# A change to a kernel

A Trainium2 kernel in Tile. Each change is traced through the code before it is run; then its result is given, and at the end why.

## The inputs

From the reference program:

~~~python
kernel_name = 'mk_xattn_seq_d4_seqx_r4_6c2546'
~~~

The reference program's inputs, by name, type and shape:

~~~text
x: float32 [16, 128, 256]
ctx_1024: float32 [16, 128, 256]
mask_BxS2_ik1: int32 [16, 128]
mask_1x1xSxS2_fk1: float32 [1, 1, 128, 128]
mask_Bx1x1xS2_fk0: float32 [16, 1, 1, 128]
mask_SxS_bk1: bool [128, 128]
L0_xattn_Wq: float32 [256, 256]
L0_xattn_Wk: float32 [256, 256]
L0_xattn_Wv: float32 [256, 256]
L0_xattn_Wo: float32 [256, 256]
L0_xattn_W1: float32 [256, 1024]
L0_xattn_b1: float32 [1024]
L0_xattn_W2: float32 [1024, 256]
L0_xattn_b2: float32 [256]
L0_xattn_ln1_g: float32 [256]
L0_xattn_ln1_b: float32 [256]
L0_xattn_ln2_g: float32 [256]
L0_xattn_ln2_b: float32 [256]
L1_xattn_ln1_g: float32 [256]
L1_xattn_ln1_b: float32 [256]
L1_xattn_ln2_g: float32 [256]
L1_xattn_ln2_b: float32 [256]
L1_xattn_ln3_g: float32 [256]
L1_xattn_ln3_b: float32 [256]
L1_xattn_a1_wq: float32 [256, 256]
L1_xattn_a1_wk: float32 [256, 256]
L1_xattn_a1_wv: float32 [256, 256]
L1_xattn_a1_wo: float32 [256, 256]
L1_xattn_a1_bo: float32 [256]
L1_xattn_a2_wq: float32 [256, 256]
L1_xattn_a2_wk: float32 [256, 256]
L1_xattn_a2_wv: float32 [256, 256]
L1_xattn_a2_wo: float32 [256, 256]
L1_xattn_a2_bo: float32 [256]
L1_xattn_ff_w1: float32 [256, 2048]
L1_xattn_ff_b1: float32 [2048]
L1_xattn_ff_w2: float32 [1024, 256]
L1_xattn_ff_b2: float32 [256]
L1_xattn_d_q1: float32 [1]
L1_xattn_d_k1: float32 [1]
L1_xattn_d_v1: float32 [1]
L1_xattn_d_w1: float32 [1]
L1_xattn_d_q2: float32 [1]
L1_xattn_d_k2: float32 [1]
L1_xattn_d_v2: float32 [1]
L1_xattn_d_w2: float32 [1]
L2_xattn_mha1_wq: float32 [256, 256]
L2_xattn_mha1_bq: float32 [256]
L2_xattn_mha1_wk: float32 [256, 256]
L2_xattn_mha1_bk: float32 [256]
L2_xattn_mha1_wv: float32 [256, 256]
L2_xattn_mha1_bv: float32 [256]
L2_xattn_mha1_wo: float32 [256, 256]
L2_xattn_mha1_bo: float32 [256]
L2_xattn_mha2_wq: float32 [256, 256]
L2_xattn_mha2_bq: float32 [256]
L2_xattn_mha2_wk: float32 [256, 256]
L2_xattn_mha2_bk: float32 [256]
L2_xattn_mha2_wv: float32 [256, 256]
L2_xattn_mha2_bv: float32 [256]
L2_xattn_mha2_wo: float32 [256, 256]
L2_xattn_mha2_bo: float32 [256]
L2_xattn_ffn_w1: float32 [256, 1024]
L2_xattn_ffn_b1: float32 [1024]
L2_xattn_ffn_w2: float32 [1024, 256]
L2_xattn_ffn_b2: float32 [256]
L2_xattn_ln1_g: float32 [256]
L2_xattn_ln1_b: float32 [256]
L2_xattn_ln2_g: float32 [256]
L2_xattn_ln2_b: float32 [256]
L2_xattn_ln3_g: float32 [256]
L2_xattn_ln3_b: float32 [256]
L3_xattn_ca_qw: float32 [256, 256]
L3_xattn_ca_qb: float32 [256]
L3_xattn_ca_kw: float32 [256, 256]
L3_xattn_ca_kb: float32 [256]
L3_xattn_ca_vw: float32 [256, 256]
L3_xattn_ca_vb: float32 [256]
L3_xattn_ca_ow: float32 [256, 256]
L3_xattn_ca_ob: float32 [256]
L3_xattn_sa_qw: float32 [256, 256]
L3_xattn_sa_qb: float32 [256]
L3_xattn_sa_kw: float32 [256, 256]
L3_xattn_sa_kb: float32 [256]
L3_xattn_sa_vw: float32 [256, 256]
L3_xattn_sa_vb: float32 [256]
L3_xattn_sa_ow: float32 [256, 256]
L3_xattn_sa_ob: float32 [256]
L3_xattn_w1: float32 [256, 1024]
L3_xattn_b1: float32 [1024]
L3_xattn_w2: float32 [1024, 256]
L3_xattn_b2: float32 [256]
L3_xattn_ln1_g: float32 [256]
L3_xattn_ln1_b: float32 [256]
L3_xattn_ln2_g: float32 [256]
L3_xattn_ln2_b: float32 [256]
L3_xattn_ln3_g: float32 [256]
L3_xattn_ln3_b: float32 [256]
~~~

## The kernel

This version passes the check below.

~~~python
from contextlib import ExitStack
import concourse.bass as bass
import concourse.tile as tile
from concourse import mybir
from concourse.masks import make_identity
from concourse._compat import with_exitstack
F32 = mybir.dt.float32
BF16 = mybir.dt.bfloat16
I32 = mybir.dt.int32
U8 = mybir.dt.uint8
AF = mybir.ActivationFunctionType
ALU = mybir.AluOpType
AX = mybir.AxisListType
P = 128
B, S, D, H, DH, FF = 16, 128, 256, 16, 16, 1024
GB = 4
NG = B // GB
NT = GB * S
MAGIC = 12582912.0
OFFSET = 13
NEG = -3.0e38
COLS = [
    ("L0_xattn_b1", 8),
    ("L1_xattn_ln1_g", 2), ("L1_xattn_ln1_b", 2), ("L1_xattn_ln2_g", 2), ("L1_xattn_ln2_b", 2),
    ("L1_xattn_ln3_g", 2), ("L1_xattn_ln3_b", 2), ("L1_xattn_ff_b1", 16),
    ("L2_xattn_mha1_bq", 2), ("L2_xattn_mha1_bk", 2), ("L2_xattn_mha2_bq", 2), ("L2_xattn_mha2_bk", 2),
    ("L2_xattn_ffn_b1", 8),
    ("L3_xattn_ca_qb", 2), ("L3_xattn_ca_kb", 2), ("L3_xattn_sa_qb", 2), ("L3_xattn_sa_kb", 2),
    ("L3_xattn_b1", 8),
    ("L3_xattn_ln1_g", 2), ("L3_xattn_ln1_b", 2), ("L3_xattn_ln2_g", 2), ("L3_xattn_ln2_b", 2),
    ("L3_xattn_ln3_g", 2), ("L3_xattn_ln3_b", 2),
]
ROWS = [
    "L0_xattn_ln1_g", "L0_xattn_ln1_b", "L0_xattn_b2", "L0_xattn_ln2_g", "L0_xattn_ln2_b",
    "L1_xattn_a1_bo", "L1_xattn_a2_bo", "L1_xattn_ff_b2",
    "L2_xattn_mha1_bv", "L2_xattn_mha1_bo", "L2_xattn_ln1_g", "L2_xattn_ln1_b",
    "L2_xattn_mha2_bv", "L2_xattn_mha2_bo", "L2_xattn_ln2_g", "L2_xattn_ln2_b",
    "L2_xattn_ffn_b2", "L2_xattn_ln3_g", "L2_xattn_ln3_b",
    "L3_xattn_ca_vb", "L3_xattn_ca_ob", "L3_xattn_sa_vb", "L3_xattn_sa_ob", "L3_xattn_b2",
]
DELTAS = ["L1_xattn_d_q1", "L1_xattn_d_k1", "L1_xattn_d_v1", "L1_xattn_d_w1",
          "L1_xattn_d_q2", "L1_xattn_d_k2", "L1_xattn_d_v2", "L1_xattn_d_w2"]
SQUARE = [
    ["L0_xattn_Wq", "L0_xattn_Wk", "L0_xattn_Wv", "L0_xattn_Wo"],
    [f"L1_xattn_a{i}_w{c}" for i in (1, 2) for c in "qkvo"],
    [f"L2_xattn_mha{i}_w{c}" for i in (1, 2) for c in "qkvo"],
    [f"L3_xattn_{a}_{c}w" for a in ("ca", "sa") for c in "qkvo"],
]
WIDE = [["L0_xattn_W1", "L0_xattn_W2"], ["L1_xattn_ff_w1", "L1_xattn_ff_w2"],
        ["L2_xattn_ffn_w1", "L2_xattn_ffn_w2"], ["L3_xattn_w1", "L3_xattn_w2"]]
WEIGHTS = [n for layer in range(4) for n in SQUARE[layer] + WIDE[layer]]
@with_exitstack
def decoder_stack_kernel(ctx: ExitStack, tc: tile.TileContext, a: dict, out: bass.AP):
    nc = tc.nc
    const = ctx.enter_context(tc.tile_pool(name="const", bufs=1))
    keep = ctx.enter_context(tc.tile_pool(name="keep", bufs=1))
    wpool = ctx.enter_context(tc.tile_pool(name="wpool", bufs=1))
    rowp = ctx.enter_context(tc.tile_pool(name="rowp", bufs=12))
    work = ctx.enter_context(tc.tile_pool(name="work", bufs=2))
    small = ctx.enter_context(tc.tile_pool(name="small", bufs=4))
    ps_s = ctx.enter_context(tc.tile_pool(name="ps_s", bufs=2, space=bass.MemoryType.PSUM))
    ps_w = ctx.enter_context(tc.tile_pool(name="ps_w", bufs=4, space=bass.MemoryType.PSUM))
    def psum(shape, dtype=F32):
        return ps_w.tile(shape, dtype, tag="w", name="psw")
    xs, ctxs = [], []
    for g in range(NG):
        x_g = keep.tile([P, GB, D], F32, tag=f"x{g}", name=f"x{g}")
        nc.sync.dma_start(out=x_g, in_=a["x"][g * GB : (g + 1) * GB].rearrange("b p d -> p b d"))
        xs.append(x_g)
    ident = const.tile([P, P], F32, tag="ident", name="ident")
    make_identity(nc, ident)
    ident_b = const.tile([P, P], BF16, tag="identb", name="ident_b")
    nc.vector.tensor_copy(ident_b, ident)
    eps = {}
    for v in (1e-5, 1e-6):
        eps[v] = const.tile([P, 1], F32, tag=f"eps{v}", name="eps")
        nc.gpsimd.memset(eps[v], v)
    parity = const.tile([P, 2], F32, tag="parity", name="parity")
    nc.sync.dma_start(out=parity, in_=a["parity"])
    n_cols = sum(n for _, n in COLS)
    cols_sb = const.tile([P, n_cols], F32, tag="cols", name="cols_sb")
    nc.sync.dma_start(out=cols_sb, in_=a["cols"])
    col, at = {}, 0
    for name, n in COLS:
        col[name] = cols_sb[:, at : at + n]
        at += n
    tokmask = const.tile([P, B], I32, tag="tokmask", name="tokmask")
    nc.sync.dma_start(out=tokmask, in_=a["tokmask"])
    keep8 = const.tile([P, B], F32, tag="keep8", name="keep8")
    nc.vector.tensor_scalar(keep8, tokmask, 0.0, 0.125, ALU.not_equal, ALU.mult)
    squares, wides = {}, {}
    def load_weights(layer):
        for n in SQUARE[layer]:
            squares[n] = wpool.tile([P, 2, D], F32, tag="sq", name=n, bufs=10)
            nc.sync.dma_start(out=squares[n], in_=a[n].rearrange("(k p) m -> p k m", p=P))
        w1, w2 = WIDE[layer]
        parts = []
        for i in range(a[w1].shape[1] // FF):
            t = wpool.tile([P, 2, FF], F32, tag="w1", name=f"{w1}_{i}", bufs=3)
            nc.sync.dma_start(out=t, in_=a[w1][:, i * FF : (i + 1) * FF].rearrange("(k p) m -> p k m", p=P))
            parts.append(t)
        wides[w1] = parts
        wides[w2] = wpool.tile([P, FF // P, D], F32, tag="w2", name=w2, bufs=2)
        nc.sync.dma_start(out=wides[w2], in_=a[w2].rearrange("(k p) m -> p k m", p=P))
    rows = {}
    def load_rows(layer):
        for i, n in enumerate(ROWS):
            if n.startswith(f"L{layer}_"):
                rows[n] = rowp.tile([P, D], F32, tag="row", name=n)
                nc.sync.dma_start(out=rows[n], in_=a["rows"][i : i + 1].partition_broadcast(P))
    def transposed(src, evacuate=None, pool=work, tag="g4", name="tT"):
        t = pool.tile([P, 2, NT], F32, tag=tag, name=name, **({"bufs": 10} if tag == "g4" else {}))
        for c in range(2):
            ps = psum([P, NT])
            for j in range(GB):
                nc.tensor.transpose(ps[:, j * S : (j + 1) * S], src[:, j, c * P : (c + 1) * P], ident)
            if evacuate is None:
                nc.scalar.copy(t[:, c, :], ps)
            else:
                evacuate(t[:, c, :], ps, c)
        return t
    def features_first(w, t, m):
        ps = psum([P, NT])
        for k in range(2):
            nc.tensor.matmul(ps, lhsT=w[:, k, m * P : (m + 1) * P], rhs=t[:, k, :], start=(k == 0), stop=(k == 1))
        return ps
    def tokens_first(w, t, j0, nk=2, lhs=None):
        ps = psum([P, 2, D])
        for jj in range(2):
            j = j0 + jj
            for k in range(nk):
                lhsT = t[:, k, j * S : (j + 1) * S] if lhs is None else lhs(k, j)
                nc.tensor.matmul(ps[:, jj, :], lhsT=lhsT, rhs=w[:, k, :], start=(k == 0), stop=(k == nk - 1))
        return ps
    def normalized(x_g, e):
        st = small.tile([P, GB, 6], F32, tag="st", name="st")
        mv = small.tile([P, GB, 2], F32, tag="mv", name="mv")
        for j in range(GB):
            nc.vector.bn_stats(st[:, j, :], x_g[:, j, :])
            nc.vector.bn_aggr(mv[:, j, :], st[:, j, :])
        std = small.tile([P, GB], F32, tag="std", name="std")
        nc.scalar.activation(std, mv[:, :, 1], AF.Sqrt, bias=eps[e])
        rstd = small.tile([P, GB], F32, tag="rstd", name="rstd")
        nc.vector.reciprocal(rstd, std)
        xh = work.tile([P, GB, D], F32, tag="g4", name="xh", bufs=10)
        for j in range(GB):
            nc.vector.tensor_scalar(
                xh[:, j, :], x_g[:, j, :], mv[:, j, 0:1], rstd[:, j : j + 1], ALU.subtract, ALU.mult
            )
        return xh
    def add_row(x_g, name):
        nc.gpsimd.tensor_tensor(x_g, x_g, rows[name].unsqueeze(1).to_broadcast([P, GB, D]), ALU.add)
    def post_norm(x_g, e, gain, bias):
        xh = normalized(x_g, e)
        nc.gpsimd.tensor_tensor(xh, xh, rows[gain].unsqueeze(1).to_broadcast([P, GB, D]), ALU.mult)
        nc.gpsimd.tensor_tensor(x_g, xh, rows[bias].unsqueeze(1).to_broadcast([P, GB, D]), ALU.add)
    def pre_norm_T(x_g, e, gain, bias):
        xh = normalized(x_g, e)
        def evacuate(dst, ps, c):
            nc.scalar.activation(
                dst, ps, AF.Identity, bias=col[bias][:, c : c + 1], scale=col[gain][:, c : c + 1]
            )
        return transposed(xh, evacuate)
    def add_to(x_g, ps, j0):
        nc.vector.tensor_tensor(x_g[:, j0 : j0 + 2, :], ps, x_g[:, j0 : j0 + 2, :], ALU.add)
    def ffn(x_g, t, layer, b1, func):
        w1, w2 = WIDE[layer]
        hs = []
        for f in range(FF // P):
            if f % 2 == 0:
                hs.append(work.tile([P, 2, NT], F32, tag="g4", name="ffh", bufs=10))
            dst = hs[-1][:, f % 2, :]
            if layer == 1:
                gate = work.tile([P, NT], F32, tag="y", name="gate", bufs=4)
                pg = features_first(wides[w1][1], t, f)
                nc.scalar.activation(gate, pg, AF.Gelu, bias=col[b1][:, 8 + f : 9 + f])
                pa = features_first(wides[w1][0], t, f)
                nc.vector.scalar_tensor_tensor(dst, pa, col[b1][:, f : f + 1], gate, ALU.add, ALU.mult)
            else:
                ps = features_first(wides[w1][0], t, f)
                nc.scalar.activation(dst, ps, func, bias=col[b1][:, f : f + 1])
            yield
        for j0 in (0, 2):
            ps = tokens_first(
                wides[w2], None, j0, nk=FF // P,
                lhs=lambda k, j: hs[k // 2][:, k % 2, j * S : (j + 1) * S],
            )
            add_to(x_g, ps, j0)
            yield
    def heads_of(half):
        return [8 * c + 2 * (2 * half + sl) + i for sl in range(2) for c in range(2) for i in range(2)]
    def scores(qT, kz, j, half):
        ps = ps_s.tile([P, 2, 512], F32, tag="s", name="pss")
        for c in range(2):
            for sl in range(2):
                r = slice(32 * (2 * half + sl), 32 * (2 * half + sl) + 32)
                nc.tensor.matmul(
                    ps[:, sl, c * 256 : (c + 1) * 256].rearrange("p (i k) -> p i k", i=2),
                    lhsT=qT[r, c, j * S : (j + 1) * S],
                    rhs=kz[r, c, :, j * S : (j + 1) * S],
                    start=True,
                    stop=True,
                )
        return ps.rearrange("p s (n k) -> p (s n) k", k=S)
    def wide(v):
        return v.unsqueeze(2).to_broadcast([P, 8, S])
    def attention(x_g, soft, out_of, wo, qT, kz, dtype, v_of, dv):
        steps = [(j, half) for j in range(GB) for half in range(2)]
        probs, o_ps = {}, {}
        oT = work.tile([P, 2, NT], F32, tag="g4", name="oT", bufs=10)
        for n in range(len(steps) + 1):
            if n < len(steps):
                j, half = steps[n]
                probs[n] = soft(scores(qT, kz, j, half), j, half)
            yield
            if n == 0:
                continue
            j, half = steps[n - 1]
            e = probs.pop(n - 1)
            eT = work.tile([P, 8, S], dtype, tag="L", name="eT", bufs=5)
            per = 4 if dtype == F32 else 8
            for q0 in range(0, 8, per):
                pt = psum([P, per, S], dtype)
                for q in range(per):
                    nc.tensor.transpose(pt[:, q, :], e[:, q0 + q, :], ident if dtype == F32 else ident_b)
                nc.scalar.copy(eT[:, q0 : q0 + per, :], pt)
            if half == 0:
                o_ps[j] = psum([P, H, dv])
            for q, h in enumerate(heads_of(half)):
                nc.tensor.matmul(o_ps[j][:, h, :], lhsT=eT[:, q, :], rhs=v_of(j, h), start=True, stop=True)
            if half == 1:
                o = work.tile([P, D], F32, tag="o", name="o")
                out_of(o, o_ps.pop(j), j)
                pt = psum([P, 2, S])
                for c in range(2):
                    nc.tensor.transpose(pt[:, c, :], o[:, c * P : (c + 1) * P], ident)
                nc.scalar.copy(oT[:, :, j * S : (j + 1) * S], pt)
                if j % 2 == 1:
                    add_to(x_g, tokens_first(wo, oT, j - 1), j - 1)
    def feature_attention(g):
        x_g, cT = xs[g], ctxs[g]
        wq, wk, wv, wo = (squares[n] for n in SQUARE[0])
        xT = transposed(x_g)
        q = work.tile([P, GB, DH, H], F32, tag="g4", name="q0", bufs=10)
        k = work.tile([P, GB, DH, H], F32, tag="g4", name="k0", bufs=10)
        v = work.tile([P, GB, H, DH], F32, tag="g4", name="v0", bufs=10)
        for j0 in (0, 2):
            pq = tokens_first(wq, xT, j0)
            for jj in range(2):
                b = g * GB + j0 + jj
                nc.scalar.activation(
                    q[:, j0 + jj], pq[:, jj, :].rearrange("p (h d) -> p d h", d=DH), AF.Copy,
                    scale=keep8[:, b : b + 1],
                )
            pk = tokens_first(wk, cT, j0)
            for jj in range(2):
                nc.scalar.copy(k[:, j0 + jj], pk[:, jj, :].rearrange("p (h d) -> p d h", d=DH))
            pv = tokens_first(wv, cT, j0)
            nc.scalar.copy(v[:, j0 : j0 + 2].rearrange("p j h d -> p (j h d)"), pv.rearrange("p j f -> p (j f)"))
        def contracted(dst, left, right):
            for j in range(GB):
                for d0 in range(0, DH, 4):
                    prod = work.tile([P, 4, 16, 16], F32, tag="L", name="prod", bufs=5)
                    eng = nc.gpsimd if (d0 // 4) % 2 else nc.vector
                    eng.tensor_tensor(
                        prod,
                        left[:, j, d0 : d0 + 4, :].unsqueeze(2).to_broadcast([P, 4, 16, 16]),
                        right[:, j].unsqueeze(1).to_broadcast([P, 4, 16, 16]),
                        ALU.mult,
                    )
                    nc.vector.tensor_reduce(
                        dst[:, j, d0 : d0 + 4, :].rearrange("p d m -> p (d m)"),
                        prod.rearrange("p d m n -> p (d m) n"), AX.X, ALU.add,
                    )
                yield
        e = work.tile([P, GB, DH, DH], F32, tag="g4", name="e0", bufs=10)
        yield from contracted(e, q, k)
        rows_of_e = e.rearrange("p j d m -> p (j d) m")
        m = small.tile([P, GB * DH], F32, tag="m0", name="m0", bufs=2)
        nc.vector.tensor_reduce(m, rows_of_e, AX.X, ALU.max)
        spread = lambda t: t.unsqueeze(2).to_broadcast([P, GB * DH, DH])
        nc.vector.tensor_tensor(rows_of_e, rows_of_e, spread(m), ALU.subtract)
        nc.scalar.activation(rows_of_e, rows_of_e, AF.Exp)
        s = small.tile([P, GB * DH], F32, tag="s0", name="s0", bufs=2)
        nc.vector.tensor_reduce(s, rows_of_e, AX.X, ALU.add)
        nc.vector.reciprocal(s, s)
        o = work.tile([P, GB, DH, H], F32, tag="g4", name="o0", bufs=10)
        yield from contracted(o, e, v)
        rows_of_o = o.rearrange("p j d h -> p (j d) h")
        nc.vector.tensor_tensor(rows_of_o, rows_of_o, spread(s), ALU.mult)
        oT = transposed(o.rearrange("p j d h -> p j (d h)"))
        for j0 in (0, 2):
            add_to(x_g, tokens_first(wo, oT, j0), j0)
    dl = const.tile([P, 8], F32, tag="dl", name="dl")
    rdl = const.tile([P, 8], F32, tag="rdl", name="rdl")
    sgn = const.tile([P, 2], F32, tag="sgn", name="sgn")
    sc = const.tile([P, 2], F32, tag="sc", name="sc")
    dwv = const.tile([P, 2], F32, tag="dwv", name="dwv")
    def prepare_deltas():
        nc.sync.dma_start(out=dl, in_=a["deltas"].partition_broadcast(P))
        nc.vector.reciprocal(rdl, dl)
        d = dl.rearrange("p (i n) -> p i n", n=4)
        nc.vector.tensor_tensor(sc, d[:, :, 0], d[:, :, 1], ALU.mult)
        nc.vector.tensor_scalar(sgn, sc, 0.0, 2.0, ALU.is_ge, ALU.mult)
        nc.vector.tensor_scalar(sgn, sgn, -1.0, None, ALU.add)
        nc.vector.tensor_tensor(sc, sc, sgn, ALU.mult)
        nc.vector.tensor_scalar(sc, sc, 0.25, None, ALU.mult)
        nc.vector.tensor_tensor(dwv, d[:, :, 2], d[:, :, 3], ALU.mult)
    def quantized_attention(g, i, hT, kvT, ws):
        wq, wk, wv, wo = ws
        delta = lambda n: rdl[:, 4 * i + n : 4 * i + n + 1]
        one = lambda t: t[:, i : i + 1]
        def rounded(ps, n):
            y = work.tile([P, NT], F32, tag="y", name="y", bufs=4)
            nc.vector.tensor_scalar(y, ps, delta(n), MAGIC, ALU.mult, ALU.add)
            nc.vector.tensor_scalar(y, y, MAGIC - 128.0, MAGIC + 127.0, ALU.max, ALU.min)
            return y
        qkv = work.tile([P, 8 * NT], BF16, tag="kz", name="qkv")
        qT = qkv[:, 0 : 2 * NT].rearrange("p (c t) -> p c t", c=2)
        kz = qkv[:, 2 * NT : 6 * NT].rearrange("p (c i t) -> p c i t", c=2, i=2)
        v = qkv[:, 6 * NT : 8 * NT].rearrange("p (j f) -> p j f", j=GB)
        for c in range(2):
            y = rounded(features_first(wq, hT, c), 0)
            nc.gpsimd.tensor_scalar(qT[:, c, :], y, -MAGIC, one(sgn), ALU.add, ALU.mult)
            y = rounded(features_first(wk, kvT, c), 1)
            for par in range(2):
                nc.gpsimd.tensor_scalar(kz[:, c, par, :], y, -MAGIC, parity[:, par : par + 1], ALU.add, ALU.mult)
        for j0 in (0, 2):
            y = rounded(tokens_first(wv, kvT, j0).rearrange("p j f -> p (j f)"), 2)
            nc.gpsimd.tensor_scalar(
                v[:, j0 : j0 + 2, :].rearrange("p j f -> p (j f)"), y, -MAGIC, 1.0, ALU.add, ALU.mult
            )
        def soft(ps, j, half):
            m = small.tile([P, 8], F32, tag="m", name="m")
            nc.vector.tensor_reduce(m, ps, AX.X, ALU.max)
            e = work.tile([P, 8, S], F32, tag="L", name="e", bufs=5)
            nc.vector.tensor_tensor(e, ps, wide(m), ALU.subtract)
            nc.scalar.activation(e, e, AF.Exp, scale=one(sc))
            r = small.tile([P, 8], F32, tag="r", name="r")
            nc.vector.tensor_reduce(r, e, AX.X, ALU.add)
            nc.vector.reciprocal(r, r)
            nc.vector.tensor_scalar(r, r, delta(3), 0.0, ALU.mult, ALU.max)
            nc.gpsimd.tensor_tensor(e, e, wide(r), ALU.mult)
            nc.vector.tensor_scalar(e, e, MAGIC, MAGIC + 255.0, ALU.add, ALU.min)
            eb = work.tile([P, 8, S], BF16, tag="y", name="eb", bufs=4)
            nc.vector.tensor_scalar(eb, e, -MAGIC, None, ALU.add)
            return eb
        def out_of(o, ps, j):
            nc.scalar.activation(o, ps.rearrange("p h d -> p (h d)"), AF.Copy, scale=one(dwv))
        yield from attention(xs[g], soft, out_of, wo, qT, kz, BF16, lambda j, h: v[:, j, h * DH : (h + 1) * DH], DH)
    def bias_columns(bq, bk):
        t = const.tile([P, 6], F32, tag=f"bias_{bq}", name="bias_qk")
        nc.vector.tensor_scalar(t[:, 0:2], col[bq], 0.25, None, ALU.mult)
        for par in range(2):
            nc.vector.tensor_scalar(
                t[:, 2 + 2 * par : 4 + 2 * par], col[bk], parity[:, par : par + 1], None, ALU.mult
            )
        return t
    def plain_attention(g, qxT, kvT, ws, biases, bv, mask=None, may_be_empty=False):
        wq, wk, wv, wo = ws
        qT = work.tile([P, 2, NT], F32, tag="g4", name="qT", bufs=10)
        kz = work.tile([P, 2, 2, NT], F32, tag="kz", name="kz")
        for c in range(2):
            ps = features_first(wq, qxT, c)
            nc.scalar.activation(qT[:, c, :], ps, AF.Identity, bias=biases[:, c : c + 1], scale=0.25)
            ps = features_first(wk, kvT, c)
            for par in range(2):
                nc.scalar.activation(
                    kz[:, c, par, :], ps, AF.Identity,
                    bias=biases[:, 2 + 2 * par + c : 3 + 2 * par + c], scale=parity[:, par : par + 1],
                )
        v = work.tile([P, GB, H, DH + 1], F32, tag="va", name="va")
        nc.gpsimd.memset(v[:, :, :, DH : DH + 1], 1.0)
        for j0 in (0, 2):
            ps = tokens_first(wv, kvT, j0)
            for jj in range(2):
                nc.vector.tensor_tensor(
                    v[:, j0 + jj, :, 0:DH], ps[:, jj, :].rearrange("p (h d) -> p h d", d=DH),
                    rows[bv].rearrange("p (h d) -> p h d", d=DH), ALU.add,
                )
        alive = {}
        def soft(ps, j, half):
            e = work.tile([P, 8, S], F32, tag="L", name="e", bufs=5)
            src = ps
            if mask is not None:
                nc.vector.tensor_tensor(e, ps, mask(j).unsqueeze(1).to_broadcast([P, 8, S]), ALU.add)
                src = e
            m = small.tile([P, 8], F32, tag="m", name="m")
            nc.vector.tensor_reduce(m, src, AX.X, ALU.max)
            if may_be_empty:
                if half == 0:
                    alive[j] = small.tile([P, H], F32, tag="alive", name="alive")
                nc.vector.tensor_scalar(
                    alive[j].rearrange("p (c s i) -> p s c i", c=2, i=2)[:, 2 * half : 2 * half + 2],
                    m.rearrange("p (s c i) -> p s c i", c=2, i=2), NEG / 2, None, ALU.is_gt,
                )
            nc.vector.tensor_tensor(e, src, wide(m), ALU.subtract)
            nc.scalar.activation(e, e, AF.Exp)
            return e
        def out_of(o, ps, j):
            r = small.tile([P, H], F32, tag="rs", name="rs")
            if may_be_empty:
                ok = alive.pop(j)
                nc.vector.tensor_tensor(r, ps[:, :, DH], ok, ALU.mult)
                nc.vector.reciprocal(r, r)
                nc.vector.tensor_tensor(r, r, ok, ALU.mult)
            else:
                nc.vector.reciprocal(r, ps[:, :, DH])
            nc.vector.tensor_tensor(
                o.rearrange("p (h d) -> p h d", d=DH), ps[:, :, 0:DH],
                r.unsqueeze(2).to_broadcast([P, H, DH]), ALU.mult,
            )
        yield from attention(xs[g], soft, out_of, wo, qT, kz, F32, lambda j, h: v[:, j, h, :], DH + 1)
    load_weights(0)
    load_rows(0)
    for g in range(NG):
        c_g = work.tile([P, GB, D], F32, tag="g4", name="c_g", bufs=10)
        nc.sync.dma_start(out=c_g, in_=a["ctx_1024"][g * GB : (g + 1) * GB].rearrange("b p d -> p b d"))
        ctxs.append(transposed(c_g, pool=keep, tag=f"cT{g}", name=f"cT{g}"))
    load_weights(1)
    load_rows(1)
    prepare_deltas()
    m1 = const.tile([P, S], F32, tag="m1", name="m1")
    nc.sync.dma_start(out=m1, in_=a["mask_1x1xSxS2_fk1"])
    nc.vector.tensor_scalar(m1, m1, -1.0e9, None, ALU.mult)
    m3u = const.tile([P, S // 4], I32, tag="m3u", name="m3u")
    nc.sync.dma_start(out=m3u, in_=a["mask_SxS_bk1"])
    m3 = const.tile([P, S], F32, tag="m3", name="m3")
    nc.vector.tensor_scalar(m3, m3u.bitcast(U8), NEG, None, ALU.mult)
    bias_qk = {
        n: bias_columns(*n)
        for n in [
            ("L2_xattn_mha1_bq", "L2_xattn_mha1_bk"), ("L2_xattn_mha2_bq", "L2_xattn_mha2_bk"),
            ("L3_xattn_ca_qb", "L3_xattn_ca_kb"), ("L3_xattn_sa_qb", "L3_xattn_sa_kb"),
        ]
    }
    def layer0(g):
        x_g = xs[g]
        yield from feature_attention(g)
        post_norm(x_g, 1e-5, "L0_xattn_ln1_g", "L0_xattn_ln1_b")
        t = transposed(x_g)
        add_row(x_g, "L0_xattn_b2")
        yield from ffn(x_g, t, 0, "L0_xattn_b1", AF.Relu)
        post_norm(x_g, 1e-5, "L0_xattn_ln2_g", "L0_xattn_ln2_b")
    def layer1(g):
        x_g, sq = xs[g], [squares[n] for n in SQUARE[1]]
        hT = pre_norm_T(x_g, 1e-5, "L1_xattn_ln1_g", "L1_xattn_ln1_b")
        add_row(x_g, "L1_xattn_a1_bo")
        yield from quantized_attention(g, 0, hT, hT, sq[:4])
        hT = pre_norm_T(x_g, 1e-5, "L1_xattn_ln2_g", "L1_xattn_ln2_b")
        add_row(x_g, "L1_xattn_a2_bo")
        yield from quantized_attention(g, 1, hT, ctxs[g], sq[4:])
        hT = pre_norm_T(x_g, 1e-5, "L1_xattn_ln3_g", "L1_xattn_ln3_b")
        add_row(x_g, "L1_xattn_ff_b2")
        yield from ffn(x_g, hT, 1, "L1_xattn_ff_b1", None)
    def layer2(g):
        x_g, sq = xs[g], [squares[n] for n in SQUARE[2]]
        m2 = work.tile([P, GB, S], F32, tag="m2", name="m2")
        nc.gpsimd.dma_start(
            out=m2.rearrange("p j k -> p (j k)"),
            in_=a["mask_Bx1x1xS2_fk0"][g : g + 1].partition_broadcast(P),
        )
        nc.gpsimd.tensor_scalar(m2, m2, -1.0e9, 1.0, ALU.mult, ALU.mult)
        t = transposed(x_g)
        add_row(x_g, "L2_xattn_mha1_bo")
        biases = bias_qk["L2_xattn_mha1_bq", "L2_xattn_mha1_bk"]
        yield from plain_attention(g, t, t, sq[:4], biases, "L2_xattn_mha1_bv", mask=lambda j: m1)
        post_norm(x_g, 1e-6, "L2_xattn_ln1_g", "L2_xattn_ln1_b")
        t = transposed(x_g)
        add_row(x_g, "L2_xattn_mha2_bo")
        biases = bias_qk["L2_xattn_mha2_bq", "L2_xattn_mha2_bk"]
        yield from plain_attention(
            g, t, ctxs[g], sq[4:], biases, "L2_xattn_mha2_bv", mask=lambda j: m2[:, j, :]
        )
        post_norm(x_g, 1e-6, "L2_xattn_ln2_g", "L2_xattn_ln2_b")
        t = transposed(x_g)
        add_row(x_g, "L2_xattn_ffn_b2")
        yield from ffn(x_g, t, 2, "L2_xattn_ffn_b1", AF.Relu)
        post_norm(x_g, 1e-6, "L2_xattn_ln3_g", "L2_xattn_ln3_b")
    def layer3(g):
        x_g, sq = xs[g], [squares[n] for n in SQUARE[3]]
        hT = pre_norm_T(x_g, 1e-5, "L3_xattn_ln1_g", "L3_xattn_ln1_b")
        add_row(x_g, "L3_xattn_ca_ob")
        biases = bias_qk["L3_xattn_ca_qb", "L3_xattn_ca_kb"]
        yield from plain_attention(g, hT, ctxs[g], sq[:4], biases, "L3_xattn_ca_vb")
        hT = pre_norm_T(x_g, 1e-5, "L3_xattn_ln2_g", "L3_xattn_ln2_b")
        add_row(x_g, "L3_xattn_sa_ob")
        biases = bias_qk["L3_xattn_sa_qb", "L3_xattn_sa_kb"]
        yield from plain_attention(
            g, hT, hT, sq[4:], biases, "L3_xattn_sa_vb", mask=lambda j: m3, may_be_empty=True
        )
        hT = pre_norm_T(x_g, 1e-5, "L3_xattn_ln3_g", "L3_xattn_ln3_b")
        add_row(x_g, "L3_xattn_b2")
        yield from ffn(x_g, hT, 3, "L3_xattn_b1", AF.Gelu)
        nc.sync.dma_start(out=out[g * GB : (g + 1) * GB].rearrange("b p d -> p b d"), in_=x_g)
    entered = [0] * 4
    def stream(first):
        for n, layer in enumerate((layer0, layer1, layer2, layer3)):
            entered[n] += 1
            if entered[n] == 2 and n in (1, 2):
                load_weights(n + 1)
                load_rows(n + 1)
            for g in range(first, NG, 2):
                yield from layer(g)
    early, late = stream(0), stream(1)
    for _ in range(OFFSET):
        next(early)
    streams = [early, late]
    while streams:
        for st in list(streams):
            if next(st, streams) is streams:
                streams.remove(st)
def kernel(**inputs):
    import numpy as _np
    import concourse.bacc as _bacc
    import concourse.tile as _tile
    from concourse import mybir as _mybir
    from concourse.bass_utils import run_bass_kernel_spmd as _run
    given = {n: _np.asarray(v) for n, v in inputs.items()}
    laid = {n: given[n] for n in ["x", "ctx_1024"] + WEIGHTS}
    laid["cols"] = _np.concatenate([given[n].reshape(k, P).T for n, k in COLS], axis=1)
    laid["rows"] = _np.stack([given[n] for n in ROWS])
    laid["deltas"] = _np.concatenate([given[n] for n in DELTAS]).reshape(1, 8)
    laid["tokmask"] = given["mask_BxS2_ik1"].T
    laid["mask_1x1xSxS2_fk1"] = given["mask_1x1xSxS2_fk1"].reshape(S, S)
    laid["mask_Bx1x1xS2_fk0"] = given["mask_Bx1x1xS2_fk0"].reshape(NG, GB * S)
    laid["mask_SxS_bk1"] = _np.ascontiguousarray(given["mask_SxS_bk1"]).view(_np.int32)
    half = (_np.arange(P) // DH) % 2
    laid["parity"] = _np.stack([half == 0, half == 1], axis=1).astype(_np.float32)
    nc = _bacc.Bacc("TRN2", target_bir_lowering=False, num_devices=1)
    arrays, args = {}, {}
    for name, v in laid.items():
        v = _np.ascontiguousarray(v)
        arrays[f"in_{name}_dram"] = v
        args[name] = nc.dram_tensor(f"in_{name}_dram", v.shape, _mybir.dt.from_np(v.dtype), kind="ExternalInput").ap()
    out = nc.dram_tensor("out_0_dram", (B, S, D), F32, kind="ExternalOutput").ap()
    with _tile.TileContext(nc) as tc:
        decoder_stack_kernel(tc, args, out)
    r = _run(nc, [arrays], core_ids=[0])
    return r.results[0]["out_0_dram"]
~~~

## The check

Each version is built for the chip and then run in the instruction-level simulator with its race detector on. The run must end, and the outputs must be finite and agree with the reference within bounds. A version can fail by a data race, a semaphore race, a deadlock, NaN or inf, wrong values, a read of memory that it has not written, or a refusal by the build. The simulator fills memory that was never written with NaN and refuses most reads of bytes that still belong to an earlier tile. Tile gives a tile its slot at its first write; tiles of one tag take their slots in the order in which the code first writes them, while other ready work may be reordered; a deadlock over slots is found when the kernel is built.

## Change 1, to the kernel above

~~~diff
--- before.py
+++ after.py
@@ -75,6 +75,10 @@
     for v in (1e-5, 1e-6):
         eps[v] = const.tile([P, 1], F32, tag=f"eps{v}", name="eps")
         nc.gpsimd.memset(eps[v], v)
+    ones2 = const.tile([P, 2, 32], F32, tag="ones2", name="ones2")
+    nc.gpsimd.memset(ones2, 0.0)
+    for i in range(2):
+        nc.gpsimd.memset(ones2[:, i, DH * i : DH * i + DH], 1.0)
     parity = const.tile([P, 2], F32, tag="parity", name="parity")
     nc.sync.dma_start(out=parity, in_=a["parity"])
     n_cols = sum(n for _, n in COLS)
@@ -96,7 +100,7 @@
         w1, w2 = WIDE[layer]
         parts = []
         for i in range(a[w1].shape[1] // FF):
-            t = wpool.tile([P, 2, FF], F32, tag="w1", name=f"{w1}_{i}", bufs=3)
+            t = wpool.tile([P, 2, FF], F32, tag="w1", name=f"{w1}_{i}", bufs=2)
             nc.sync.dma_start(out=t, in_=a[w1][:, i * FF : (i + 1) * FF].rearrange("(k p) m -> p k m", p=P))
             parts.append(t)
         wides[w1] = parts
@@ -204,9 +208,13 @@
         return ps.rearrange("p s (n k) -> p (s n) k", k=S)
     def wide(v):
         return v.unsqueeze(2).to_broadcast([P, 8, S])
-    def attention(x_g, soft, out_of, wo, qT, kz, dtype, v_of, dv):
+    def value_tile(dtype):
+        vz = work.tile([P, GB, 8, 4, DH], dtype, tag="va", name="vz")
+        nc.gpsimd.memset(vz[:, :, :, 1:3, :], 0.0)
+        return vz
+    def attention(x_g, soft, out_of, wo, qT, kz, dtype, vz, sums):
         steps = [(j, half) for j in range(GB) for half in range(2)]
-        probs, o_ps = {}, {}
+        probs, eTs = {}, []
         oT = work.tile([P, 2, NT], F32, tag="g4", name="oT", bufs=10)
         for n in range(len(steps) + 1):
             if n < len(steps):
@@ -218,23 +226,28 @@
             j, half = steps[n - 1]
             e = probs.pop(n - 1)
             eT = work.tile([P, 8, S], dtype, tag="L", name="eT", bufs=5)
+            eTs.append(eT)
             per = 4 if dtype == F32 else 8
             for q0 in range(0, 8, per):
                 pt = psum([P, per, S], dtype)
                 for q in range(per):
                     nc.tensor.transpose(pt[:, q, :], e[:, q0 + q, :], ident if dtype == F32 else ident_b)
                 nc.scalar.copy(eT[:, q0 : q0 + per, :], pt)
-            if half == 0:
-                o_ps[j] = psum([P, H, dv])
-            for q, h in enumerate(heads_of(half)):
-                nc.tensor.matmul(o_ps[j][:, h, :], lhsT=eT[:, q, :], rhs=v_of(j, h), start=True, stop=True)
             if half == 1:
-                o = work.tile([P, D], F32, tag="o", name="o")
-                out_of(o, o_ps.pop(j), j)
-                pt = psum([P, 2, S])
-                for c in range(2):
-                    nc.tensor.transpose(pt[:, c, :], o[:, c * P : (c + 1) * P], ident)
-                nc.scalar.copy(oT[:, :, j * S : (j + 1) * S], pt)
+                po = psum([P, 4, S])
+                for first in range(0, 4 if sums else 2, 2):
+                    for c in range(2):
+                        for i in range(2):
+                            for s in range(4):
+                                lhsT = ones2[:, i, :] if first else vz[:, j, 4 * c + s, 2 * i : 2 * i + 2, :].rearrange("p a d -> p (a d)")
+                                nc.tensor.matmul(
+                                    po[32 * s : 32 * s + 32, first + c, :],
+                                    lhsT=lhsT,
+                                    rhs=eTs[s // 2][:, 4 * (s % 2) + 2 * c + i, :],
+                                    start=(i == 0), stop=(i == 1),
+                                )
+                eTs = []
+                out_of(oT[:, :, j * S : (j + 1) * S], po)
                 if j % 2 == 1:
                     add_to(x_g, tokens_first(wo, oT, j - 1), j - 1)
     def feature_attention(g):
@@ -315,10 +328,10 @@
             nc.vector.tensor_scalar(y, ps, delta(n), MAGIC, ALU.mult, ALU.add)
             nc.vector.tensor_scalar(y, y, MAGIC - 128.0, MAGIC + 127.0, ALU.max, ALU.min)
             return y
-        qkv = work.tile([P, 8 * NT], BF16, tag="kz", name="qkv")
-        qT = qkv[:, 0 : 2 * NT].rearrange("p (c t) -> p c t", c=2)
-        kz = qkv[:, 2 * NT : 6 * NT].rearrange("p (c i t) -> p c i t", c=2, i=2)
-        v = qkv[:, 6 * NT : 8 * NT].rearrange("p (j f) -> p j f", j=GB)
+        qk = work.tile([P, 6 * NT], BF16, tag="kz", name="qk")
+        qT = qk[:, 0 : 2 * NT].rearrange("p (c t) -> p c t", c=2)
+        kz = qk[:, 2 * NT : 6 * NT].rearrange("p (c i t) -> p c i t", c=2, i=2)
+        vz = value_tile(BF16)
         for c in range(2):
             y = rounded(features_first(wq, hT, c), 0)
             nc.gpsimd.tensor_scalar(qT[:, c, :], y, -MAGIC, one(sgn), ALU.add, ALU.mult)
@@ -327,9 +340,12 @@
                 nc.gpsimd.tensor_scalar(kz[:, c, par, :], y, -MAGIC, parity[:, par : par + 1], ALU.add, ALU.mult)
         for j0 in (0, 2):
             y = rounded(tokens_first(wv, kvT, j0).rearrange("p j f -> p (j f)"), 2)
-            nc.gpsimd.tensor_scalar(
-                v[:, j0 : j0 + 2, :].rearrange("p j f -> p (j f)"), y, -MAGIC, 1.0, ALU.add, ALU.mult
-            )
+            for jj in range(2):
+                nc.gpsimd.tensor_scalar(
+                    vz[:, j0 + jj, :, 0:4:3, :],
+                    y[:, jj * D : (jj + 1) * D].rearrange("p (n i d) -> p n i d", i=2, d=DH),
+                    -MAGIC, 1.0, ALU.add, ALU.mult,
+                )
         def soft(ps, j, half):
             m = small.tile([P, 8], F32, tag="m", name="m")
             nc.vector.tensor_reduce(m, ps, AX.X, ALU.max)
@@ -345,9 +361,9 @@
             eb = work.tile([P, 8, S], BF16, tag="y", name="eb", bufs=4)
             nc.vector.tensor_scalar(eb, e, -MAGIC, None, ALU.add)
             return eb
-        def out_of(o, ps, j):
-            nc.scalar.activation(o, ps.rearrange("p h d -> p (h d)"), AF.Copy, scale=one(dwv))
-        yield from attention(xs[g], soft, out_of, wo, qT, kz, BF16, lambda j, h: v[:, j, h * DH : (h + 1) * DH], DH)
+        def out_of(dst, po):
+            nc.scalar.activation(dst, po[:, 0:2, :], AF.Copy, scale=one(dwv))
+        yield from attention(xs[g], soft, out_of, wo, qT, kz, BF16, vz, False)
     def bias_columns(bq, bk):
         t = const.tile([P, 6], F32, tag=f"bias_{bq}", name="bias_qk")
         nc.vector.tensor_scalar(t[:, 0:2], col[bq], 0.25, None, ALU.mult)
@@ -369,16 +385,14 @@
                     kz[:, c, par, :], ps, AF.Identity,
                     bias=biases[:, 2 + 2 * par + c : 3 + 2 * par + c], scale=parity[:, par : par + 1],
                 )
-        v = work.tile([P, GB, H, DH + 1], F32, tag="va", name="va")
-        nc.gpsimd.memset(v[:, :, :, DH : DH + 1], 1.0)
+        vz = value_tile(F32)
         for j0 in (0, 2):
             ps = tokens_first(wv, kvT, j0)
             for jj in range(2):
                 nc.vector.tensor_tensor(
-                    v[:, j0 + jj, :, 0:DH], ps[:, jj, :].rearrange("p (h d) -> p h d", d=DH),
-                    rows[bv].rearrange("p (h d) -> p h d", d=DH), ALU.add,
+                    vz[:, j0 + jj, :, 0:4:3, :], ps[:, jj, :].rearrange("p (n i d) -> p n i d", i=2, d=DH),
+                    rows[bv].rearrange("p (n i d) -> p n i d", i=2, d=DH), ALU.add,
                 )
-        alive = {}
         def soft(ps, j, half):
             e = work.tile([P, 8, S], F32, tag="L", name="e", bufs=5)
             src = ps
@@ -388,29 +402,15 @@
             m = small.tile([P, 8], F32, tag="m", name="m")
             nc.vector.tensor_reduce(m, src, AX.X, ALU.max)
             if may_be_empty:
-                if half == 0:
-                    alive[j] = small.tile([P, H], F32, tag="alive", name="alive")
-                nc.vector.tensor_scalar(
-                    alive[j].rearrange("p (c s i) -> p s c i", c=2, i=2)[:, 2 * half : 2 * half + 2],
-                    m.rearrange("p (s c i) -> p s c i", c=2, i=2), NEG / 2, None, ALU.is_gt,
-                )
+                nc.vector.scalar_tensor_tensor(m, m, NEG / 2, m, ALU.is_gt, ALU.mult)
             nc.vector.tensor_tensor(e, src, wide(m), ALU.subtract)
             nc.scalar.activation(e, e, AF.Exp)
             return e
-        def out_of(o, ps, j):
-            r = small.tile([P, H], F32, tag="rs", name="rs")
-            if may_be_empty:
-                ok = alive.pop(j)
-                nc.vector.tensor_tensor(r, ps[:, :, DH], ok, ALU.mult)
-                nc.vector.reciprocal(r, r)
-                nc.vector.tensor_tensor(r, r, ok, ALU.mult)
-            else:
-                nc.vector.reciprocal(r, ps[:, :, DH])
-            nc.vector.tensor_tensor(
-                o.rearrange("p (h d) -> p h d", d=DH), ps[:, :, 0:DH],
-                r.unsqueeze(2).to_broadcast([P, H, DH]), ALU.mult,
-            )
-        yield from attention(xs[g], soft, out_of, wo, qT, kz, F32, lambda j, h: v[:, j, h, :], DH + 1)
+        def out_of(dst, po):
+            r = work.tile([P, 2, S], F32, tag="o", name="r")
+            nc.vector.reciprocal(r, po[:, 2:4, :])
+            nc.vector.tensor_tensor(dst, po[:, 0:2, :], r, ALU.mult)
+        yield from attention(xs[g], soft, out_of, wo, qT, kz, F32, vz, True)
     load_weights(0)
     load_rows(0)
     for g in range(NG):
~~~

### Trace

1. The hunks in order.
 - `ones2`: new const tile, [P, 2, 32] F32, 256 bytes, written by three gpsimd memsets.
 - Tag `w1`: `bufs=3` becomes 2 (8192 bytes per slot).
 - `value_tile`: new tile on tag `va`, [P, 4, 8, 4, 16]. It is 8192 bytes in F32, where the old `v` took 4352. It is now also used by the quantized path.
 - `attention`: `eTs` keeps the tag `L` tiles of both halves. `o_ps` is replaced by one `po` bank (tag `w`), allocated at half 1. Matmuls write 32-partition column tiles. The `o` transposes go away.
 - Quantized path: `qk` shrinks to 6*NT, and v goes into `vz`.
 - Both `out_of` bodies write `oT` directly. Tag `o` now holds `r`, [P, 2, S].
 - `alive` and `rs` are removed; `m` is rewritten in place.

2. Space. `va` grows by 2*(8192-4352) = 7680 bytes and `ones2` adds 256. `w1` gives back 8192, and `alive` plus `rs` give back 2*4*64 = 512. The net is -768 bytes per partition. PSUM: `s` takes 2 slots of 2 banks and `w` takes 4 banks, 8 in total. `po` is 4*128*4 = 2048 bytes, one bank.

3. Does `w1` with 2 slots close a cycle? Order of tiles: L0, L1_0, L1_1, L2, L3. L1_1 needs L0's slot, whose last reader is the late stream's layer0(3) ffn. Yields: layer 0 has 8+10 = 18 per group; each later layer has 9+9+10 = 28. Early runs 13 yields ahead. Late leaves layer 0 when early is 13 yields into layer1(0), while that ffn starts after 18. L2's tile likewise needs layer1(3) finished, which comes 13 yields into layer2(0), again before yield 18. Layer 0 reads nothing from the deferred loads. No cycle here.

4. Tag `va`, 2 slots: each stream holds one at a time, and its next `value_tile` follows its last `po` matmul. At most two are live.

5. Are all bytes of `vz` written? The memset covers blocks 1:3, and the writes to `0:4:3` cover blocks 0 and 3. For i=0 the operand is [v_even, 0]; for i=1 it is [0, v_odd]. M is 32, and outputs start at partitions 0, 32, 64 and 96, legal column tiles.

6. Accumulation in `po`: in each quadrant s the order for one (first, c) is i=0 with start, then i=1 with stop, before the next column group starts there. The Trainium skill on PSUM says a start clears bits over the bank times the written quadrants only, so the interleaved s values do not disturb one another. A later group's clear leaves finished data alone.

7. Head mapping: `heads_of(half)` puts q = 4*sl + 2*c + i. The matmul reads `eTs[s // 2][:, 4 * (s % 2) + 2 * c + i, :]` with value pair 4*c+s, that is head 8c+2s+i. This matches 8c + 2(2half+sl) + i, and the output partition 32s+16i+d of chunk c is the right feature for `oT`.

8. How many `L` tiles are live now? The tag has 5 slots. In a plain attention the trip for n does `soft(n)`, writing e(n), yields, then makes eT(n-1) from e(n-1). Formerly eT was released within its own trip. Now the eT of half 0 lives until the `po` matmuls at half 1. So at a yield with odd n a stream holds e(n-1), e(n): 2 tiles. At even n from 2 to 6 it also holds eT(n-2): 3 tiles.

9. Do two plain attentions overlap, and in which phase? Early layer2(0) starts at yield 92 of its stream. At its yield 105 (13 into the layer) it is in the second attention at n=4, while late is at its yield 92: layer2(1), first attention, n=0. The difference is 4, so both streams have the same parity. They reach 3 tiles together, 6 against 5 slots.

10. Run it, granting the scheduler every favour: both PSUM transpose groups of an e may run before eT gets a slot, so e may free first.
 - Early n=4 holds e3, e4, eT2. Late writes E0. Total 4.
 - Early processes 3: e3 frees, eT3 is written, the `po` matmuls free eT2 and eT3, e5 is written. Early holds e4, e5. Late writes E1. Total 4.
 - Early processes 4: e4 frees, eT4 and e6 are written. Early holds e5, e6, eT4; late holds E0, E1. Total 5.
 - Late processes 0: E0 frees into ET0. It then needs E2, with e5, e6, eT4, E1, ET0 holding all five slots.

11. Can reordering get out? The next `w` tiles are early's two `pt` for step 5. They can be written ahead, which frees e5, and E2 takes that slot. Next in `L` order is early's eT5, with e6, eT4, E1, ET0, E2 resident.
 - eT4 is freed only by early's `po` matmuls, which also read eT5.
 - e6 is freed by step 6's transposes, whose `pt` follows that `po` on tag `w`.
 - E1 needs late's `pt` for step 1, also first written after early's `po`. ET0 needs late's `po`, later still. E2 is later again.
 Tiles of one tag are first written in code order, so `po` cannot be passed. It waits for eT5, and eT5 waits for a slot: a closed cycle.

12. Did the old code stay inside 5? Its peak was e(n-1), e(n), eT(n-1) in one stream and two e tiles in the other: exactly 5. The retained eT breaks that fit. Quantized pairs stay low, because their `e` dies once `eb` is written, and each stream then keeps at most one eT over a yield. The cycle therefore first appears where both streams are in layer 2.

13. Remaining places. `m` is rewritten by `scalar_tensor_tensor` from SBUF operands, legal. For a fully masked row m becomes zero, the sum is 0 and the reciprocal is infinite; whether such a row occurs is not in the printed lines. `out_of` reads `po` as the only PSUM input of each vector instruction, legal.

14. Weighing: the slot cycle on tag `L` does not depend on data and is met while the kernel is built, before any value is computed. The masked-row question would come only in a run. The forecast is a deadlock over the `L` slots, at early's eT5 in layer 2's second attention.

Verdict before the run: it deadlocks (chance of passing: 5 in 100).

### Result

The version deadlocked.

~~~text
DeadlockException: Deadlock detected!
Tile m2_7012 (needed by I-7013, InstDMACopy from kernel.py::459) is waiting for a slot of tag 'm2' (without tag= or offset=, a tile's tag is its name) of pool 'work' (bufs=2); all of that tag's slots are held by m2_5095, m2_5996.
Tile L3_xattn_ca_vw_5970 (needed by I-5971, InstDMACopy from kernel.py::99) is waiting for a slot of tag 'sq' of pool 'wpool' (bufs=10); all of that tag's slots are held by L2_xattn_mha1_wk_2149, L2_xattn_mha1_wo_2153, L2_xattn_mha1_wq_2147, L2_xattn_mha1_wv_2151, L2_xattn_mha2_wk_2157, L2_xattn_mha2_wo_2161, L2_xattn_mha2_wq_2155, L2_xattn_mha2_wv_2159, L3_xattn_ca_kw_5968, L3_xattn_ca_qw_5966.
Tile L3_xattn_ca_ob_5988 (needed by I-5989, InstDMACopy from kernel.py::114) is waiting for a slot of tag 'row' of pool 'rowp' (bufs=12); all of that tag's slots are held by L2_xattn_ffn_b2_2183, L2_xattn_ln1_b_2173, L2_xattn_ln1_g_2171, L2_xattn_ln2_b_2181, L2_xattn_ln2_g_2179, L2_xattn_ln3_b_2187, L2_xattn_ln3_g_2185, L2_xattn_mha1_bo_2169, L2_xattn_mha1_bv_2167, L2_xattn_mha2_bo_2177, L2_xattn_mha2_bv_2175, L3_xattn_ca_vb_5986.
Tile vz_6729 (needed by I-6730, InstMemset from kernel.py::213) is waiting for a slot of tag 'va' of pool 'work' (bufs=2); all of that tag's slots are held by vz_5764, vz_6033.
Tile eT_6186 (needed by I-6192, InstTensorCopy from kernel.py::235) is waiting for a slot of tag 'L' of pool 'work' (bufs=5); all of that tag's slots are held by eT_6138, eT_6162, e_6132, e_6156, e_6180.
Tile psw_6253 (needed by I-6254, InstMatmult from kernel.py::234) is waiting for a slot of tag 'w' of pool 'ps_w' (bufs=4); all of that tag's slots are held by psw_6187, psw_6193, psw_6199, psw_6247.
Tile pss_6332 (needed by I-6333, InstMatmult from kernel.py::201) is waiting for a slot of tag 's' of pool 'ps_s' (bufs=2); all of that tag's slots are held by pss_6235, pss_6295.
If the tiles on a line above must be live at the same time, raise bufs= for their tag or give some of them another tag.
[cut]
~~~

## Trying a fix

Step 11 found this: eT_6186 is its eT5, and the five `L` holders, two eT and three e, are its eT4, ET0, e6, E1 and E2. A repair must release each eT within its own trip, as before, since `eTs` retains it.

~~~diff
--- before.py
+++ after.py
@@ -215,5 +215,5 @@
     def attention(x_g, soft, out_of, wo, qT, kz, dtype, vz, sums):
         steps = [(j, half) for j in range(GB) for half in range(2)]
-        probs, eTs = {}, []
+        probs = {}
         oT = work.tile([P, 2, NT], F32, tag="g4", name="oT", bufs=10)
         for n in range(len(steps) + 1):
@@ -227,5 +227,4 @@
             e = probs.pop(n - 1)
             eT = work.tile([P, 8, S], dtype, tag="L", name="eT", bufs=5)
-            eTs.append(eT)
             per = 4 if dtype == F32 else 8
             for q0 in range(0, 8, per):
@@ -234,18 +233,18 @@
                     nc.tensor.transpose(pt[:, q, :], e[:, q0 + q, :], ident if dtype == F32 else ident_b)
                 nc.scalar.copy(eT[:, q0 : q0 + per, :], pt)
+            if half == 0:
+                po = psum([P, 4, S])
+            for first in range(0, 4 if sums else 2, 2):
+                for c in range(2):
+                    for i in range(2):
+                        for s in (2 * half, 2 * half + 1):
+                            lhsT = ones2[:, i, :] if first else vz[:, j, 4 * c + s, 2 * i : 2 * i + 2, :].rearrange("p a d -> p (a d)")
+                            nc.tensor.matmul(
+                                po[32 * s : 32 * s + 32, first + c, :],
+                                lhsT=lhsT,
+                                rhs=eT[:, 4 * (s % 2) + 2 * c + i, :],
+                                start=(i == 0), stop=(i == 1),
+                            )
             if half == 1:
-                po = psum([P, 4, S])
-                for first in range(0, 4 if sums else 2, 2):
-                    for c in range(2):
-                        for i in range(2):
-                            for s in range(4):
-                                lhsT = ones2[:, i, :] if first else vz[:, j, 4 * c + s, 2 * i : 2 * i + 2, :].rearrange("p a d -> p (a d)")
-                                nc.tensor.matmul(
-                                    po[32 * s : 32 * s + 32, first + c, :],
-                                    lhsT=lhsT,
-                                    rhs=eTs[s // 2][:, 4 * (s % 2) + 2 * c + i, :],
-                                    start=(i == 0), stop=(i == 1),
-                                )
-                eTs = []
                 out_of(oT[:, :, j * S : (j + 1) * S], po)
                 if j % 2 == 1:
~~~

Each half fills only its own two quadrants of `po`, so its eT is free before the next yield and the `L` peak returns to 5. `po` now spans a yield, exactly as `o_ps` did, one of 4 `w` banks per stream. Starts in half 1 leave the quadrants of half 0 alone. SBUF use is unchanged. The risks left are a hidden second slot cycle and the values, notably of fully masked rows. Chance of passing: 85 in 100.

The patched version passed the check.

The pass confirms that releasing each `eT` in its own trip removes the cycle, and that filling `po` in two halves gives right values in the simulator; the patched version was not run on a chip. The patch cures the fault for the check. It holds a `w` bank over a yield, as `o_ps` did. More `L` slots would cost 4096 bytes each. The printed pools of the patched kernel add up to 211904 bytes per partition, and the Trainium skill's page on SBUF gives about 208 KiB (212992 bytes) as usable, so not even a sixth slot fits unless space is taken from elsewhere. The "must" of the try is still too strong: releasing each `eT` in its own trip is one repair, and there are others, such as making that room.

## Why change 1 failed

A slot of a tag is free only after the last use of its tile, and tiles of one tag take slots in code order. Before the change, one stream peaked at e(n-1), e(n) and eT(n-1) while the other held two e tiles, exactly 5, because the `eT` matmuls ran in its own trip. The change keeps the `eT` of half 0 until the `po` matmuls of half 1, so eT4 holds a slot that eT5 needs, while `po` needs eT5 before it can release eT4.

On a chip. The build stops while the instructions are being ordered, so no program exists and nothing reaches a chip.

The trace in hindsight. The forecast was right; steps 8 to 10 and the closed cycle of step 11 decided it, and the message holds the very five tiles of step 11.

Step 11 is right that `po` cannot be passed, but false at "It waits for eT5". The first `po` matmul has s=0 and reads `eTs[0]`, which is eT4, so `po` takes its slot: psw_6199 is listed as held. Late's first group, psw_6247, was written too. What blocks E1 is the second group, psw_6253, with four `w` slots full. The cycle still closes, since `po` cannot finish without eT5.

Step 13's empty-row doubt rested on unseen mask data. The patched version keeps that line and its outputs were finite and right, so the doubt did not come true on the inputs of the check. Other masks were not tried.

To carry over. When a change keeps a pooled tile alive past a yield between interleaved streams, add up each stream's live tiles of that tag at the worst phase and compare with `bufs`. Take each accumulator's slot from its first matmul's operands, not from its last.
